# A change to a kernel

A Trainium2 kernel in raw Bass. Each change is traced through the code before it is run; then its result is given, and at the end why.

## The inputs

From the reference program:

~~~python
kernel_name = 'mk_gnn_preln_d1_gnn_r32_4359fb'
_drawn_inputs = setup_inputs
def setup_inputs(seed: int=0):
    np.random.seed(seed)
    _w = jnp.asarray
    def _rec_inputs():
        import jax
        import jax.numpy as jnp
        _gk = jax.random.key(seed)
        x = -0.0003713 + 1 * jax.random.normal(jax.random.fold_in(_gk, 1), (3125, 128), jnp.float32)
        _s = jax.random.randint(jax.random.fold_in(_gk, 2), (25000,), 0, 3125, jnp.int32)
        _d = jax.random.randint(jax.random.fold_in(_gk, 3), (25000,), 0, 3125, jnp.int32)
        _loop = jnp.arange(3125, dtype=jnp.int32)
        src = jnp.concatenate([_s, _d, _loop])
        dst = jnp.concatenate([_d, _s, _loop])
        _o = jnp.argsort(dst, stable=True)
        src = src[_o]
        dst = dst[_o]
        edge_attr_32 = 0.000312547 + 1.00004 * jax.random.normal(jax.random.fold_in(_gk, 11), (53125, 32), jnp.float32)
        return (x, src, dst, edge_attr_32)
    x, src, dst, edge_attr_32 = _rec_inputs()
    def _L0_gnn_setup():
        import jax, jax.numpy as jnp
        import numpy as np
        N = 3125
        E = 15625
        C_IN = 128
        C_OUT = 128
        C_EDGE = 32
        MESSAGE_STEPS = 2
        def _xavier(key, fan_in, fan_out):
            limit = float(np.sqrt(6.0 / (fan_in + fan_out)))
            return jax.random.uniform(key, (fan_in, fan_out), jnp.float32, -limit, limit)
        key = jax.random.key(seed)
        k = jax.random.split(key, 6)
        x = jax.random.normal(k[0], (N, C_IN), jnp.float32)
        edge_index = jax.random.randint(k[1], (2, E), 0, N, jnp.int64)
        edge_attr = jax.random.normal(k[2], (E, C_EDGE), jnp.float32)
        We1 = _xavier(k[3], 2 * C_IN + C_EDGE, C_OUT)
        be1 = jnp.zeros((C_OUT,), jnp.float32)
        We2 = _xavier(k[4], C_OUT, C_OUT)
        be2 = jnp.zeros((C_OUT,), jnp.float32)
        bias = jnp.zeros((C_OUT,), jnp.float32)
        return {'x': x, 'edge_index': edge_index, 'edge_attr': edge_attr, 'We1': We1, 'be1': be1, 'We2': We2, 'be2': be2, 'bias': bias}
    _L0_gnn_all = _L0_gnn_setup()
    _L0_gnn_in = {k: v for k, v in _L0_gnn_all.items() if k in ('We1', 'be1', 'We2', 'be2', 'bias')}
    del _L0_gnn_all
    return {'x': x, 'src': src, 'dst': dst, 'edge_attr_32': edge_attr_32, 'L0_gnn_We1': _L0_gnn_in['We1'], 'L0_gnn_be1': _L0_gnn_in['be1'], 'L0_gnn_We2': _L0_gnn_in['We2'], 'L0_gnn_be2': _L0_gnn_in['be2'], 'L0_gnn_bias': _L0_gnn_in['bias']}
def setup_inputs(seed=0):
    import zlib
    import numpy as np
    out = dict(_drawn_inputs(seed))
    spreads = {'L0_gnn_be1': (0.0, 0.1), 'L0_gnn_be2': (0.0, 0.1), 'L0_gnn_bias': (0.0, 0.1)}
    factors = {}
    for name, (base, spread) in spreads.items():
        noise = np.random.default_rng([zlib.crc32(name.encode()), seed]).standard_normal(out[name].shape)
        drawn = base * np.exp(spread * noise) if base else spread * noise
        out[name] = jnp.asarray(drawn.astype(out[name].dtype))
    for name, factor in factors.items():
        out[name] = (out[name] * factor).astype(out[name].dtype)
    return out
~~~

## The kernel

This version passes the check below. Parts that the changes do not touch are left out, as marked.

~~~python
import concourse.bass as bass
from concourse import mybir
from contextlib import ExitStack
N = 3125
E = 53125
C = 128
CE = 32
STEPS = 2
P = 128
NODE_TILES = -(-N // P)
NP = NODE_TILES * P
TILES = 4
EDGE_GROUP = TILES * P
GROUPS = -(-E // EDGE_GROUP)
EP = GROUPS * EDGE_GROUP
WINDOW = 64
U = 4
ITERS = GROUPS // U
LAG = 3
BY_PE = [1, 1]
PE_GROUP = 2
PARTS = 3
MB = 2
BATCH = 4
BATCHES = [(b, min(BATCH, NODE_TILES - b)) for b in range(0, NODE_TILES, BATCH)]
K_PRE = WINDOW + CE + 1
CHUNK = NP // 8
EPS = 1e-5
LOOP_TILES = ITERS - LAG
TAIL_TILES = NODE_TILES - LOOP_TILES
TURNS = LOOP_TILES + 1
assert GROUPS % U == 0 and NP % 8 == 0 and CHUNK <= 512 and TAIL_TILES == 2 and N + WINDOW <= NP
def gnn_kernel(nc, x, src_groups, dst_groups, dst_row, src_row, group_base, edge_t, we1, be1, we2, be2, bias, p_tab, q_tab, out):
    fp32, bf16, i32, i16 = mybir.dt.float32, mybir.dt.bfloat16, mybir.dt.int32, mybir.dt.int16
    ALU = mybir.AluOpType
    ACT = mybir.ActivationFunctionType
    AX = mybir.AxisListType
# ... lines 38 to 41 left out
    with ctx:
        def sb(name, shape, dt=fp32):
            return ctx.enter_context(nc.sbuf_tensor(name, shape, dt))
        def sem(name):
            return ctx.enter_context(nc.semaphore(name))
# ... lines 47 to 59 left out
        tile_out = sb("tile_out", [P, TAIL_TILES, 2, C])
# ... lines 61 to 73 left out
        lhs = sb("lhs", [K_PRE, U, EDGE_GROUP])
# ... lines 75 to 77 left out
        gath = sb("gath", [P, U, TILES, C])
        act_in = sb("act_in", [P, U, TILES, C])
        onehot = sb("onehot", [P, U, TILES, WINDOW])
        node_ids = sb("node_ids", [P, NODE_TILES, P], i16)
        src_rows = sb("src_rows", [P, max(BY_PE) * P], i32)
        src_rows16 = sb("src_rows16", [P, max(BY_PE) * P], i16)
        src_onehot = sb("src_onehot", [P, max(BY_PE), NODE_TILES, P], bf16)
        p_parts = [sb(f"p_parts{s}", [P, NODE_TILES, PARTS, C], bf16) for s in range(STEPS)]
        rest = [sb(f"rest{k}", [P, BATCH, C]) for k in range(2)]
        dst_f = sb("dst_f", [P, TILES])
        onehot_all = norm[:, :, :].rearrange("p t c -> p (t c)")
        bank = [ctx.enter_context(nc.psum_tensor(f"bank{b}", [P, 512], fp32)) for b in range(8)]
# ... lines 90 to 117 left out
        window_in = [sem(f"window_in{u}") for u in range(U)]
        idx_in = [sem(f"idx_in{u}") for u in range(U)]
        groups_started = sem("groups_started")
        gath_zero = sem("gath_zero")
        ids_ready = sem("ids_ready")
        srcrow_in = sem("srcrow_in")
        src16_ready = sem("src16_ready")
        src_onehot_ready = sem("src_onehot_ready")
        first_parts = sem("first_parts")
        parts_ready = sem("parts_ready")
        gathered = [sem(f"gathered{u}") for u in range(U)]
        picks_built = sem("picks_built")
# ... lines 130 to 132 left out
        relu_done = sem("relu_done")
# ... lines 134 to 145 left out
        updated = sem("updated")
# ... lines 147 to 149 left out
        tile_staged = sem("tile_staged")
        stored = sem("stored")
        marker = sb("marker", [1, 1])
        TABLE_DMAS = [len(BATCHES)] + [TURNS] * (STEPS - 1)
        W_DMAS, T_DMAS = 4 + 2 * U, 2
        block = ctx.enter_context(nc.Block())
        by_dma = [[TILES - (BY_PE[s] if u == PE_GROUP else 0) for u in range(U)] for s in range(STEPS)]
        def rows_before(s, i, u):
            return sum(by_dma[r][u] for r in range(s)) * ITERS + by_dma[s][u] * i
        def outside_flag(eng):
            eng.wait_ge(outside_ready, 1)
            return eng.value_load(outside[0:1, 0:1], min_val=0, max_val=1)
        @block.sync
        def _(sp):
            def load_x(b, t0, n):
                sp.dma_start(x_sb[:, t0:t0 + n, :], x_v[:, t0:t0 + n, :]).then_inc(x_in[b], 16)
            load_x(0, *BATCHES[0])
            sp.dma_start(dst_pt[:, :, :], dst_groups).then_inc(tables_in, 16)
            sp.dma_start(base_all[:, :], group_base.to_broadcast([P, GROUPS])).then_inc(tables_in, 16)
            for b in range(1, len(BATCHES)):
                load_x(b, *BATCHES[b])
            sp.dma_start(w1sd[:, :, :], we1[0:2 * C, :].rearrange("(k p) c -> p k c", k=2)).then_inc(weights_in, 16)
            for u in range(U):
                sp.dma_start(rhs[WINDOW:WINDOW + CE, u, :], we1[2 * C:2 * C + CE, :]).then_inc(weights_in, 16)
                sp.dma_start(rhs[WINDOW + CE:K_PRE, u, :], be1).then_inc(weights_in, 16)
            sp.dma_start(w2[:, :], we2).then_inc(weights_in, 16)
# ... lines 176 to 193 left out
            def load_src_row(s, i, first):
                if not first:
                    sp.wait_ge(src16_ready, s * ITERS + i)
                n = BY_PE[s] * P
                end = (PE_GROUP + 1) * EDGE_GROUP
                sp.dma_start(src_rows[:, 0:n], src_row[bass.ds(i, 1), end - n:end].to_broadcast([P, n])
                             ).then_inc(srcrow_in, 16)
            def load_window(s, i, u):
                base = sp.value_load(base_all[0:1, bass.ds(i * U + u, 1)], min_val=0, max_val=N)
                sp.dma_start(rhs[0:WINDOW, u, :], q_tab[s][bass.ds(base, WINDOW), :]).then_inc(window_in[u], 16)
            def general_group(s, g):
                seq = s * GROUPS + g
                sp.wait_ge(gen_group_done, seq + 1)
                sp.dma_start(src_idx[:, 0, :], src_groups[:, bass.ds(g, 1), :].rearrange("p g j -> p (g j)")
                             ).then_inc(gen_in, 16)
                sp.dma_start(src_idx[:, 1, :], dst_groups[:, bass.ds(g, 1), :].rearrange("p g j -> p (g j)")
                             ).then_inc(gen_in, 16)
                sp.dma_start(lhs[WINDOW:WINDOW + CE, 0, :], edge_t[:, bass.ds(g * EDGE_GROUP, EDGE_GROUP)]
                             ).then_inc(gen_in, 16)
# ... lines 213 to 233 left out
        def _(pool):
            nc.gpsimd.memset(ident[:, :], 0.0).then_inc(ident_zero, 1)
            pool.wait_ge(ident_zero, 1)
            nc.gpsimd.affine_select(out=ident[:, :], in_=ident[:, :], compare_op=ALU.not_equal, fill=1.0, base=0,
                                    pattern=[[-1, P]], channel_multiplier=1).then_inc(ident_ready, 1)
            nc.gpsimd.iota(iota_part[:, :], pattern=[[0, 1]], base=0, channel_multiplier=1,
                           allow_small_or_imprecise_dtypes=True)
            nc.gpsimd.iota(iota_nodes[:, 0:WINDOW], pattern=[[1, WINDOW]], base=0, channel_multiplier=0,
                           allow_small_or_imprecise_dtypes=True)
            nc.gpsimd.memset(eps[:, :], EPS)
            nc.gpsimd.memset(ones[:, :], 1.0).then_inc(consts_ready, 1)
            pool.wait_ge(consts_ready, 1)
            nc.gpsimd.iota(first_node[:, :, :].rearrange("p (i u) j -> p i (u j)", u=U), pattern=[[P, ITERS], [0, U * TILES]],
                           base=-(LAG - 1) * P, channel_multiplier=0, allow_small_or_imprecise_dtypes=True).then_inc(ids_ready, 1)
            pool.wait_ge(ids_ready, 1)
            nc.gpsimd.memset(lhs[WINDOW + CE:K_PRE, :, :], 1.0).then_inc(bias_ready, 1)
            pool.wait_ge(bias_ready, 1)
            nc.gpsimd.memset(gath[:, PE_GROUP, TILES - max(BY_PE):TILES, :], 0.0).then_inc(gath_zero, 1)
            nc.gpsimd.iota(node_ids[:, :, :], pattern=[[P, NODE_TILES], [0, P]], base=0, channel_multiplier=1,
                           allow_small_or_imprecise_dtypes=True).then_inc(ids_ready, 1)
            for s in range(STEPS):
                nc.gpsimd.memset(msgT[s][:, :], 0.0).then_inc(msg_zero, 1)
            def windowed_group(s, i, u, first):
                if not first:
                    pool.wait_ge(sum_done, s * GROUPS + i * U + u - U + 1)
                pool.wait_ge(idx_in[u], 16 * (s * ITERS + i + 1))
                pool.sem_inc(groups_started, 1)
                for j in range(by_dma[s][u]):
                    nc.gpsimd.indirect_dma_start(gath[:, u, j, :], None, p_tab[s],
                                                 bass.IndirectOffsetOnAxis(ap=src_idx[:, u, j:j + 1], axis=0)
                                                 ).then_inc(gathered[u], 16)
            def general_group(s, g):
                seq = s * GROUPS + g
                pool.wait_ge(gen_in, 48 * (seq + 1))
                pool.sem_inc(groups_started, 1)
                for k, tab in enumerate((p_tab[s], q_tab[s])):
                    for j in range(TILES):
                        nc.gpsimd.indirect_dma_start(gath[:, k, j, :], None, tab,
                                                     bass.IndirectOffsetOnAxis(ap=src_idx[:, k, j:j + 1], axis=0)
                                                     ).then_inc(gen_gathered, 16)
            flag = outside_flag(pool)
            pool.wait_ge(gath_zero, 1)
            for s in range(STEPS):
                pool.wait_ge(p_stored[s], 16 * TABLE_DMAS[s])
                with pool.If(flag == 0):
                    for u in range(U):
                        windowed_group(s, 0, u, s == 0)
                    with pool.Fori(1, ITERS) as i:
                        for u in range(U):
                            windowed_group(s, i, u, False)
                with pool.Else():
                    pool.wait_ge(q_stored[s], 16 * TABLE_DMAS[s])
                    if s == 0:
                        nc.gpsimd.iota(iota_nodes[:, :], pattern=[[1, NP]], base=0, channel_multiplier=0,
                                       allow_small_or_imprecise_dtypes=True).then_inc(all_nodes_ready, 1)
                    with pool.Fori(0, GROUPS) as g:
                        general_group(s, g)
        @block.scalar
        def _(act):
            def stage_table(b, t0, n, banks, prod, staged, to):
                act.wait_ge(prod, b + 1)
                nc.scalar.activation(to[:, t0:t0 + n, :],
                                     bank[banks + b % 2][:, 0:n * C].rearrange("p (t c) -> p t c", c=C), ACT.Copy
                                     ).then_inc(staged, 1)
            def store_q(b, t0, n):
                act.wait_ge(q_staged, b + 1)
                act.dma_start(q_v[0][:, t0:t0 + n, :], norm[:, t0:t0 + n, :]).then_inc(q_stored[0], 16)
            def part_first(t0, n):
                nc.scalar.activation(p_parts[0][:, t0:t0 + n, 0, :], stage[:, t0:t0 + n, :], ACT.Copy
                                     ).then_inc(first_parts, 1)
            def root(b, t0, n):
                act.wait_ge(stats_done, b + 1)
                nc.scalar.activation(rstd[:, t0:t0 + n, :], mv[:, t0:t0 + n, 1:2], ACT.Sqrt, bias=eps[:, :]
                                     ).then_inc(std_done, 1)
# ... lines 308 to 328 left out
            store_q(len(BATCHES) - 1, *BATCHES[-1])
            nc.scalar.activation(deg_one[:, :], iota_part[0:2, :].to_broadcast([2, NP]), ACT.Copy).then_inc(deg_ready, 1)
            def relu_group(s, i, u):
                act.wait_ge(sum_done, s * GROUPS + i * U + u + 1)
                nc.scalar.activation(act_in[:, u, :, :], act_in[:, u, :, :], ACT.Relu).then_inc(relu_done, 1)
            def send_tiles(s, t, first, n=1, split=False):
# ... lines 335 to 337 left out
                if s < STEPS - 1:
                    if not first:
                        act.wait_ge(p_stored[s + 1], 16 * t)
                        act.wait_ge(q_stored[s + 1], 16 * t)
                        if split:
                            act.wait_ge(parts_ready, len(BATCHES) + t)
                    nc.scalar.activation(tile_out[:, 0:n, :, :], bank[7][:, 0:n * 2 * C].rearrange(
                        "p (t k c) -> p t k c", t=n, k=2), ACT.Copy).then_inc(tile_staged, 1)
                    act.wait_ge(tile_staged, seq + 1)
                    for k, (tab, is_stored) in enumerate(((p_tab, p_stored), (q_tab, q_stored))):
                        act.dma_start(tab[s + 1][rows, :].rearrange("(t p) c -> p t c", t=n), tile_out[:, 0:n, k, :]
# ... lines 349 to 352 left out
                else:
                    if not first:
                        act.wait_ge(stored, 16 * t)
                    nc.scalar.activation(tile_out[:, 0:n, 0, :], bank[7][:, 0:n * C].rearrange(
                        "p (t c) -> p t c", t=n), ACT.Copy).then_inc(tile_staged, 1)
                    act.wait_ge(tile_staged, seq + 1)
                    act.dma_start(out[rows, :].rearrange("(t p) c -> p t c", t=n), tile_out[:, 0:n, 0, :]
                                  ).then_inc(stored, 16)
            def narrow_src_row(s, i, first):
                turn = s * ITERS + i
                act.wait_ge(srcrow_in, 16 * (turn + 1))
                if not first:
                    act.wait_ge(src_onehot_ready, turn)
                n = BY_PE[s] * P
                nc.scalar.activation(src_rows16[:, 0:n], src_rows[:, 0:n], ACT.Copy).then_inc(src16_ready, 1)
            def windowed_iteration(s, i, tile, first_tile=False, last=False):
                for u in range(U):
                    if u == U - 1 and tile:
                        send_tiles(s, i - LAG, first_tile, split=True)
                    if u == PE_GROUP and not last:
                        narrow_src_row(s, i + 1, False)
                    if u == PE_GROUP and last and s < STEPS - 1:
                        narrow_src_row(s + 1, 0, False)
                    relu_group(s, i, u)
# ... lines 377 to 398 left out
        def _(pe):
            pe.wait_ge(ident_ready, 1)
            pe.wait_ge(consts_ready, 1)
            def project(which, b, t0, n, prod, staged):
                if b >= 2:
                    pe.wait_ge(staged, b - 1)
                for j in range(n):
                    t = t0 + j
                    last = nc.tensor.matmul(bank[2 * which + b % 2][:, j * C:(j + 1) * C],
                                            hT[:, t * P:(t + 1) * P], w1sd[:, which, :], start=True, stop=True)
                last.then_inc(prod, 1)
            def transpose(b, t0, n):
                pe.wait_ge(norm_done, b + 1)
                if b >= 2:
                    pe.wait_ge(hT0_done, b - 1)
                for j in range(n):
                    last = nc.tensor.transpose(bank[4 + b % 2][:, j * P:(j + 1) * P], norm[:, t0 + j, :], ident[:, :])
                last.then_inc(transposed, 1)
            for b, (t0, n) in enumerate(BATCHES):
# ... lines 418 to 420 left out
                if b >= 1:
                    pe.wait_ge(hT0_done, b)
                    project(0, b - 1, *BATCHES[b - 1], p_prod, p_staged)
            pe.wait_ge(hT0_done, len(BATCHES))
            project(0, len(BATCHES) - 1, *BATCHES[-1], p_prod, p_staged)
            pe.wait_ge(extremes_ready, 1)
# ... lines 427 to 430 left out
            def pre_activation(s, i, u, first):
                done = s * GROUPS + i * U + u
                pe.wait_ge(window_in[u], 32 * (s * ITERS + i + 1))
                pe.wait_ge(picks_built, done + 1)
                if not first:
                    pe.wait_ge(sum_done, done - U + 1)
                for j in range(by_dma[s][u]):
                    last = nc.tensor.matmul(bank[u][:, j * C:(j + 1) * C], lhs[:, u, j * P:(j + 1) * P], rhs[:, u, :],
                                            start=True, stop=True)
                if u == PE_GROUP:
                    pe.wait_ge(src_onehot_ready, s * ITERS + i + 1)
                    for m in range(BY_PE[s]):
                        j = TILES - BY_PE[s] + m
                        o = bank[u][:, j * C:(j + 1) * C]
                        nc.tensor.matmul(o, lhs[:, u, j * P:(j + 1) * P], rhs[:, u, :], start=True, stop=False)
                        for t in range(NODE_TILES):
                            for part in range(PARTS):
                                last = nc.tensor.matmul(o, src_onehot[:, m, t, :], p_parts[s][:, t, part, :], start=False,
                                                        stop=(t, part) == (NODE_TILES - 1, PARTS - 1))
                last.then_inc(pre_done, 1)
            def sum_messages(s, seq, u, first):
                pe.wait_ge(sum_onehot_built, seq + 1)
                pe.wait_ge(relu_done, seq + 1)
                if not first:
                    pe.wait_ge(msgs_added, seq - MB + 1)
                m = bank[4 + u % MB]
                for j in range(TILES):
                    last = nc.tensor.matmul(m[:, 0:WINDOW], act_in[:, u, j, :], onehot[:, u, j, :],
                                            start=(j == 0), stop=(j == TILES - 1))
                if s == 0:
                    for j in range(TILES):
                        half = onehot[:, u, j, :].bitcast(bf16).rearrange("p (n two) -> p n two", two=2)[:, :, 1]
                        last = nc.tensor.matmul(m[0:1, WINDOW:2 * WINDOW],
                                                ones[:, :].bitcast(bf16)[:, 1:2], half,
                                                start=(j == 0), stop=(j == TILES - 1))
                last.then_inc(msgs_summed, 1)
            def update_tiles(s, t, first, n=1):
                nodes = bass.ds(t * P, n * P)
                if not first:
                    pe.wait_ge(updated, s * TURNS + t)
                rows = 1 if s < STEPS - 1 else 2
                nc.tensor.matmul(bank[6][:, 0:n * P], w2[:, :], msgT[s][:, nodes], start=True, stop=False)
                nc.tensor.matmul(bank[6][:, 0:n * P], tail_rows[0:rows, :], deg_one[0:rows, nodes],
                                 start=False, stop=True).then_inc(update_prod, 1)
            def finish_tiles(s, t, first, n=1):
                seq = s * TURNS + t
                pe.wait_ge(updated, seq + 1)
                if not first:
                    pe.wait_ge(tile_staged, seq)
                for j in range(n):
                    h = h_tile[:, j * P:(j + 1) * P]
                    if s < STEPS - 1:
                        last = nc.tensor.matmul(bank[7][:, j * 2 * C:(j + 1) * 2 * C], h,
                                                w1sd[:, :, :].rearrange("p k c -> p (k c)"), start=True, stop=True)
                    else:
                        o = bank[7][:, j * C:(j + 1) * C]
                        nc.tensor.matmul(o, h, ident[:, :], start=True, stop=False)
                        last = nc.tensor.matmul(o, ident[:, :],
                                                x_sb[:, bass.ds(t + j, 1), :].rearrange("p t c -> p (t c)"),
                                                start=False, stop=True)
                last.then_inc(tile_prod, 1)
            def windowed_iteration(s, i, first, tile, first_tile=False):
                for u in range(U):
                    if u == U - 1 and tile:
                        pe.wait_ge(msgs_added, s * GROUPS + i * U)
                        update_tiles(s, i - LAG, first_tile and s == 0)
                    if first and u == PE_GROUP:
                        pe.wait_ge(parts_ready, len(BATCHES) + s * TURNS)
                    pre_activation(s, i, u, first and s == 0)
                    if u >= 2 or not first:
                        seq = s * GROUPS + i * U + u - 2
                        sum_messages(s, seq, (u - 2) % U, first and s == 0 and u - 2 < MB)
                if tile:
                    finish_tiles(s, i - LAG, first_tile and s == 0)
            def general_group(s, g):
                seq = s * GROUPS + g
                pe.wait_ge(gen_in, 48 * (seq + 1))
                for j in range(TILES):
                    last = nc.tensor.matmul(bank[0][:, j * C:(j + 1) * C],
                                            lhs[WINDOW:K_PRE, 0, j * P:(j + 1) * P],
                                            rhs[WINDOW:K_PRE, 0, :], start=True, stop=True)
                last.then_inc(gen_pre, 1)
                per_group = TILES * (2 if s == 0 else 1)
                sums_before = g * per_group + (0 if s == 0 else 2 * TILES * GROUPS)
                for j in range(TILES):
                    pe.wait_ge(gen_onehot, seq * TILES + j + 1)
                    for k in range(8):
                        last = nc.tensor.matmul(bank[k][:, 0:CHUNK], act_in[:, 0, j, :],
                                                onehot_all[:, k * CHUNK:(k + 1) * CHUNK], start=True, stop=True)
                    last.then_inc(gen_summed, 1)
                    if s == 0:
                        pe.wait_ge(gen_added, sums_before + 2 * j + 1)
                        for k in range(8):
                            last = nc.tensor.matmul(bank[k][0:1, 0:CHUNK], ones[:, :],
                                                    onehot_all[:, k * CHUNK:(k + 1) * CHUNK], start=True, stop=True)
                        last.then_inc(gen_summed, 1)
            flag = outside_flag(pe)
            pe.wait_ge(bias_ready, 1)
            pe.wait_ge(p_staged, len(BATCHES))
            pe.wait_ge(q_staged, len(BATCHES))
            for s in range(STEPS):
                with pe.If(flag == 0):
                    windowed_iteration(s, 0, True, False)
                    with pe.Fori(1, LAG) as i:
                        windowed_iteration(s, i, False, False)
                    windowed_iteration(s, LAG, False, True, True)
# ... lines 537 to 541 left out
                with pe.Else():
                    with pe.Fori(0, GROUPS) as g:
                        general_group(s, g)
                    pe.wait_ge(step_done, s + 1)
                    update_tiles(s, 0, s == 0)
                    finish_tiles(s, 0, s == 0)
                    with pe.Fori(1, LOOP_TILES) as t:
                        update_tiles(s, t, False)
                        finish_tiles(s, t, False)
                update_tiles(s, LOOP_TILES, False, TAIL_TILES)
                finish_tiles(s, LOOP_TILES, False, TAIL_TILES)
        @block.vector
        def _(dve):
            chain = [0]
            def link(ins):
                chain[0] += 1
                ins.then_inc(dve_chain, 1)
                dve.wait_ge(dve_chain, chain[0])
            def tile_stats(b, t0, n):
                dve.wait_ge(x_in[b], 16)
                for t in range(t0, t0 + n):
                    last = nc.vector.bn_stats(stats[:, t, :], x_sb[:, t, :])
                last.then_inc(stats_link, 1)
            def tile_variance(b, t0, n):
                dve.wait_ge(stats_link, b + 1)
                for t in range(t0, t0 + n):
                    last = nc.vector.bn_aggr(mv[:, t, :], stats[:, t, :])
                last.then_inc(stats_done, 1)
            def invert_std(b, t0, n):
                dve.wait_ge(std_done, b + 1)
                nc.vector.reciprocal(rstd[:, t0:t0 + n, :], rstd[:, t0:t0 + n, :]).then_inc(rstd_ready, 1)
            def normalize(b, t0, n):
                dve.wait_ge(stats_done, b + 1)
                dve.wait_ge(rstd_ready, b + 1)
                for t in range(t0, t0 + n):
                    last = nc.vector.tensor_scalar(norm[:, t, :], x_sb[:, t, :], mv[:, t, 0:1], rstd[:, t, :],
                                                   ALU.subtract, ALU.mult)
                last.then_inc(norm_done, 1)
# ... lines 580 to 606 left out
            dve.wait_ge(outside_sum, 1)
            nc.vector.tensor_scalar(outside[:, :], bank[7][0:1, 0:1], 1.0, None, ALU.min).then_inc(outside_ready, 1)
            def split(parts, src, seq):
                n = src.shape[1]
                r = [rest[k][:, 0:n, :] for k in range(2)]
                out = [parts[:, :, k, :] for k in range(PARTS)]
                nc.vector.tensor_tensor(r[0], src, out[0], ALU.subtract).then_inc(split_link, 1)
                dve.wait_ge(split_link, 2 * seq + 1)
                nc.vector.tensor_scalar(out[1], r[0], 1.0, None, ALU.mult).then_inc(split_link, 1)
                dve.wait_ge(split_link, 2 * seq + 2)
                nc.vector.tensor_tensor(out[2], r[0], out[1], ALU.subtract).then_inc(parts_ready, 1)
            def split_tiles(s, t, n=1):
                dve.wait_ge(first_parts, len(BATCHES) + t + 1)
                dve.wait_ge(parts_ready, len(BATCHES) + t)
                split(p_parts[s + 1][:, bass.ds(t, n), :, :], tile_out[:, 0:n, 0, :],
                      len(BATCHES) + t)
            def build_src_onehot(s, i, first):
                dve.wait_ge(src16_ready, s * ITERS + i + 1)
                for m in range(BY_PE[s]):
                    last = nc.vector.tensor_tensor(
                        src_onehot[:, m, :, :],
                        src_rows16[:, m * P:(m + 1) * P].unsqueeze(1).to_broadcast([P, NODE_TILES, P]),
                        node_ids[:, :, :], ALU.is_equal)
                last.then_inc(src_onehot_ready, 1)
            def build_picks(s, i, u, first):
                k = i * U + u
                done = s * GROUPS + k
                dve.wait_ge(dstrow_in[u], 16 * (s * ITERS + i + 1))
                if not first:
                    dve.wait_ge(pre_done, done - U + 1)
                nc.vector.tensor_scalar(lhs[0:WINDOW, u, :], dst_rows[:, u, :],
                                        window_node[:, bass.ds(k, 1)], None, ALU.is_equal).then_inc(picks_built, 1)
            def build_sum_onehot(s, i, u, first):
                k = i * U + u
                if not first:
                    dve.wait_ge(msgs_summed, s * GROUPS + k - U + 1)
                nc.vector.tensor_tensor(onehot[:, u, :, :],
                                        rel[:, bass.ds(k, 1), :].rearrange("p g j -> p (g j)").unsqueeze(2)
                                        .to_broadcast([P, TILES, WINDOW]),
                                        iota_nodes[:, 0:WINDOW].unsqueeze(1).to_broadcast([P, TILES, WINDOW]),
                                        ALU.is_equal).then_inc(sum_onehot_built, 1)
            def add_gathered(s, seq, it, u, first):
                dve.wait_ge(pre_done, seq + 1)
                dve.wait_ge(gathered[u], 16 * it)
                if not first:
                    dve.wait_ge(msgs_summed, seq - U + 2)
                nc.vector.tensor_tensor(act_in[:, u, :, :].rearrange("p j c -> p (j c)"), bank[u][:, :],
                                        gath[:, u, :, :].rearrange("p j c -> p (j c)"), ALU.add
                                        ).then_inc(sum_done, 1)
            def window_base(k):
                return dve.value_load(base_all[0:1, bass.ds(k, 1)], min_val=0, max_val=N)
            def add_messages(s, base, seq, u, first):
                dve.wait_ge(msgs_summed, seq + 1)
                if not first:
                    dve.wait_ge(msgs_added, seq)
                if s == 0:
                    nc.vector.tensor_tensor(deg_one[0:1, bass.ds(base, WINDOW)], deg_one[0:1, bass.ds(base, WINDOW)],
                                            bank[4 + u % MB][0:1, WINDOW:2 * WINDOW], ALU.add)
                nc.vector.tensor_tensor(msgT[s][:, bass.ds(base, WINDOW)], msgT[s][:, bass.ds(base, WINDOW)],
                                        bank[4 + u % MB][:, 0:WINDOW], ALU.add).then_inc(msgs_added, 1)
            def update_h(s, t, first, n=1):
                seq = s * TURNS + t
                nodes = bass.ds(t * P, n * P)
                h = h_tile[:, 0:n * P]
                dve.wait_ge(update_prod, seq + 1)
                if not first:
                    dve.wait_ge(tile_prod, seq)
                    dve.wait_ge(h_kept, seq if s == 0 else TURNS)
                nc.vector.tensor_tensor(h, hT[:, nodes], bank[6][:, 0:n * P], ALU.add).then_inc(updated, 1)
                if s < STEPS - 1:
                    dve.wait_ge(updated, seq + 1)
                    nc.vector.tensor_scalar(hT[:, nodes], h, 1.0, None, ALU.mult).then_inc(h_kept, 1)
            def windowed_iteration(s, i, first, tile, first_tile=False, last=False):
                for u in range(U):
                    if u < U - 1 or not last:
                        ahead = u + 1
                        build_picks(s, i + ahead // U, ahead % U, first and s == 0 and ahead < U)
                    build_sum_onehot(s, i, u, first and s == 0)
                    if u == U - 1 and tile and not first_tile and s < STEPS - 1:
                        split_tiles(s, i - LAG - 1)
                    if u >= 1 or not first:
                        seq = s * GROUPS + i * U + u - 1
                        it = rows_before(s, i + (u >= 1), (u - 1) % U)
                        add_gathered(s, seq, it, (u - 1) % U, first and s == 0)
                    if u >= 3 or not first:
                        k = i * U + u - 3
                        add_messages(s, window_base(k), s * GROUPS + k, (u - 3) % U, first and s == 0 and u == 3)
                    if u == PE_GROUP + 1 and not last:
                        build_src_onehot(s, i + 1, False)
                    if u == 1 and first and s > 0:
                        split_tiles(s - 1, LOOP_TILES, TAIL_TILES)
                if tile:
                    update_h(s, i - LAG, first_tile and s == 0)
            def general_group(s, g):
                seq = s * GROUPS + g
                dve.wait_ge(gen_pre, seq + 1)
                dve.wait_ge(gen_gathered, 2 * TILES * 16 * (seq + 1))
                nc.vector.tensor_copy(dst_f[:, :], src_idx[:, 1, :])
                a = act_in[:, 0, :, :].rearrange("p j c -> p (j c)")
                glink(nc.vector.tensor_tensor(a, bank[0][:, :], gath[:, 0, :, :].rearrange("p j c -> p (j c)"),
                                              ALU.add), s, g)
                glink(nc.vector.tensor_tensor(a, a, gath[:, 1, :, :].rearrange("p j c -> p (j c)"), ALU.add), s, g)
                glink(nc.vector.tensor_scalar(a, a, 0.0, None, ALU.max), s, g)
                per_group = TILES * (2 if s == 0 else 1)
                sums_before = g * per_group + (0 if s == 0 else 2 * TILES * GROUPS)
                for j in range(TILES):
                    nc.vector.tensor_scalar(onehot_all[:, :], iota_nodes[:, :], dst_f[:, j:j + 1], None,
                                            ALU.is_equal).then_inc(gen_onehot, 1)
                    n = j * (2 if s == 0 else 1)
                    dve.wait_ge(gen_summed, sums_before + n + 1)
                    for k in range(8):
                        m = msgT[s][:, k * CHUNK:(k + 1) * CHUNK]
                        last = nc.vector.tensor_tensor(m, m, bank[k][:, 0:CHUNK], ALU.add)
                    last.then_inc(gen_added, 1)
                    dve.wait_ge(gen_added, sums_before + n + 1)
                    if s == 0:
                        dve.wait_ge(gen_summed, sums_before + n + 2)
                        for k in range(8):
                            d = deg_one[0:1, k * CHUNK:(k + 1) * CHUNK]
                            last = nc.vector.tensor_tensor(d, d, bank[k][0:1, 0:CHUNK], ALU.add)
                        last.then_inc(gen_added, 1)
                        dve.wait_ge(gen_added, sums_before + n + 2)
                nc.vector.memset(marker[:, :], 0.0).then_inc(gen_group_done, 1)
            links = [0]
            def glink(ins, s, g):
                ins.then_inc(gen_link, 1)
                links[0] = links[0] % 3 + 1
                dve.wait_ge(gen_link, 3 * (s * GROUPS + g) + links[0])
            def split_first(batches):
                for b in batches:
                    t0, n = BATCHES[b]
                    dve.wait_ge(first_parts, b + 1)
                    if b >= 1:
                        dve.wait_ge(parts_ready, b)
                    split(p_parts[0][:, t0:t0 + n, :, :], stage[:, t0:t0 + n, :], b)
            flag = outside_flag(dve)
            dve.wait_ge(msg_zero, STEPS)
            for s in range(STEPS):
                with dve.If(flag == 0):
                    if s == 0:
                        dve.wait_ge(gath_zero, 1)
                        split_first(range(0, 3))
                    build_picks(s, 0, 0, s == 0)
                    if s == 0:
                        dve.wait_ge(ids_ready, 2)
                        split_first(range(3, len(BATCHES)))
                        dve.wait_ge(deg_ready, 1)
                    build_src_onehot(s, 0, s == 0)
                    windowed_iteration(s, 0, True, False)
                    with dve.Fori(1, LAG) as i:
                        windowed_iteration(s, i, False, False)
# ... lines 758 to 781 left out
def kernel(x, src, dst, edge_attr_32, L0_gnn_We1, L0_gnn_be1, L0_gnn_We2, L0_gnn_be2, L0_gnn_bias):
# ... lines 783 to 785 left out
    def padded(a, rows, fill=0):
        a = np.asarray(a)
        return np.concatenate([a, np.full((rows - a.shape[0], *a.shape[1:]), fill, a.dtype)])
# ... lines 789 to 803 left out
    args = {k: nc.dram_tensor(k, a.shape, mybir.dt.from_np(a.dtype), kind="ExternalInput").ap()
            for k, a in arrays.items()}
    tables = {k: [nc.dram_tensor(f"{k}{s}", (NP, C), mybir.dt.float32, kind="Internal").ap() for s in range(STEPS)]
              for k in ("p_tab", "q_tab")}
    out = nc.dram_tensor("out", (NP, C), mybir.dt.float32, kind="ExternalOutput").ap()
# ... lines 809 to 811 left out
~~~

## The check

Each version is built for the chip and then run in the instruction-level simulator with its race detector on. The run must end, and the outputs must be finite and agree with the reference within bounds. A version can fail by a data race, a semaphore race, a deadlock, NaN or inf, wrong values, a read of memory that it has not written, or a refusal by the build. The simulator fills memory that was never written with NaN and refuses most reads of bytes that still belong to an earlier tile.

## Change 1, to the kernel above

~~~diff
--- before.py
+++ after.py
@@ -17,7 +17,6 @@
 U = 4
 ITERS = GROUPS // U
 LAG = 3
-BY_PE = [1, 1]
 PE_GROUP = 2
 PARTS = 3
 MB = 2
@@ -79,9 +78,9 @@
         act_in = sb("act_in", [P, U, TILES, C])
         onehot = sb("onehot", [P, U, TILES, WINDOW])
         node_ids = sb("node_ids", [P, NODE_TILES, P], i16)
-        src_rows = sb("src_rows", [P, max(BY_PE) * P], i32)
-        src_rows16 = sb("src_rows16", [P, max(BY_PE) * P], i16)
-        src_onehot = sb("src_onehot", [P, max(BY_PE), NODE_TILES, P], bf16)
+        src_rows = sb("src_rows", [P, P], i32)
+        src_rows16 = sb("src_rows16", [P, P], i16)
+        src_onehot = sb("src_onehot", [P, NODE_TILES, P], bf16)
         p_parts = [sb(f"p_parts{s}", [P, NODE_TILES, PARTS, C], bf16) for s in range(STEPS)]
         rest = [sb(f"rest{k}", [P, BATCH, C]) for k in range(2)]
         dst_f = sb("dst_f", [P, TILES])
@@ -118,11 +117,12 @@
         window_in = [sem(f"window_in{u}") for u in range(U)]
         idx_in = [sem(f"idx_in{u}") for u in range(U)]
         groups_started = sem("groups_started")
-        gath_zero = sem("gath_zero")
         ids_ready = sem("ids_ready")
         srcrow_in = sem("srcrow_in")
         src16_ready = sem("src16_ready")
         src_onehot_ready = sem("src_onehot_ready")
+        rows_fetched = sem("rows_fetched")
+        rows_joined = sem("rows_joined")
         first_parts = sem("first_parts")
         parts_ready = sem("parts_ready")
         gathered = [sem(f"gathered{u}") for u in range(U)]
@@ -153,9 +153,10 @@
         TABLE_DMAS = [len(BATCHES)] + [TURNS] * (STEPS - 1)
         W_DMAS, T_DMAS = 4 + 2 * U, 2
         block = ctx.enter_context(nc.Block())
-        by_dma = [[TILES - (BY_PE[s] if u == PE_GROUP else 0) for u in range(U)] for s in range(STEPS)]
+        by_dma = [TILES - (u == PE_GROUP) for u in range(U)]
+        fetched = bank[4 + MB - 1][:, 2 * WINDOW:2 * WINDOW + PARTS * C]
         def rows_before(s, i, u):
-            return sum(by_dma[r][u] for r in range(s)) * ITERS + by_dma[s][u] * i
+            return by_dma[u] * (s * ITERS + i)
         def outside_flag(eng):
             eng.wait_ge(outside_ready, 1)
             return eng.value_load(outside[0:1, 0:1], min_val=0, max_val=1)
@@ -194,9 +195,8 @@
             def load_src_row(s, i, first):
                 if not first:
                     sp.wait_ge(src16_ready, s * ITERS + i)
-                n = BY_PE[s] * P
                 end = (PE_GROUP + 1) * EDGE_GROUP
-                sp.dma_start(src_rows[:, 0:n], src_row[bass.ds(i, 1), end - n:end].to_broadcast([P, n])
+                sp.dma_start(src_rows[:, :], src_row[bass.ds(i, 1), end - P:end].to_broadcast([P, P])
                              ).then_inc(srcrow_in, 16)
             def load_window(s, i, u):
                 base = sp.value_load(base_all[0:1, bass.ds(i * U + u, 1)], min_val=0, max_val=N)
@@ -248,7 +248,6 @@
             pool.wait_ge(ids_ready, 1)
             nc.gpsimd.memset(lhs[WINDOW + CE:K_PRE, :, :], 1.0).then_inc(bias_ready, 1)
             pool.wait_ge(bias_ready, 1)
-            nc.gpsimd.memset(gath[:, PE_GROUP, TILES - max(BY_PE):TILES, :], 0.0).then_inc(gath_zero, 1)
             nc.gpsimd.iota(node_ids[:, :, :], pattern=[[P, NODE_TILES], [0, P]], base=0, channel_multiplier=1,
                            allow_small_or_imprecise_dtypes=True).then_inc(ids_ready, 1)
             for s in range(STEPS):
@@ -258,7 +257,7 @@
                     pool.wait_ge(sum_done, s * GROUPS + i * U + u - U + 1)
                 pool.wait_ge(idx_in[u], 16 * (s * ITERS + i + 1))
                 pool.sem_inc(groups_started, 1)
-                for j in range(by_dma[s][u]):
+                for j in range(by_dma[u]):
                     nc.gpsimd.indirect_dma_start(gath[:, u, j, :], None, p_tab[s],
                                                  bass.IndirectOffsetOnAxis(ap=src_idx[:, u, j:j + 1], axis=0)
                                                  ).then_inc(gathered[u], 16)
@@ -272,7 +271,6 @@
                                                      bass.IndirectOffsetOnAxis(ap=src_idx[:, k, j:j + 1], axis=0)
                                                      ).then_inc(gen_gathered, 16)
             flag = outside_flag(pool)
-            pool.wait_ge(gath_zero, 1)
             for s in range(STEPS):
                 pool.wait_ge(p_stored[s], 16 * TABLE_DMAS[s])
                 with pool.If(flag == 0):
@@ -363,8 +361,7 @@
                 act.wait_ge(srcrow_in, 16 * (turn + 1))
                 if not first:
                     act.wait_ge(src_onehot_ready, turn)
-                n = BY_PE[s] * P
-                nc.scalar.activation(src_rows16[:, 0:n], src_rows[:, 0:n], ACT.Copy).then_inc(src16_ready, 1)
+                nc.scalar.activation(src_rows16[:, :], src_rows[:, :], ACT.Copy).then_inc(src16_ready, 1)
             def windowed_iteration(s, i, tile, first_tile=False, last=False):
                 for u in range(U):
                     if u == U - 1 and tile:
@@ -434,20 +431,19 @@
                 pe.wait_ge(picks_built, done + 1)
                 if not first:
                     pe.wait_ge(sum_done, done - U + 1)
-                for j in range(by_dma[s][u]):
+                for j in range(TILES):
                     last = nc.tensor.matmul(bank[u][:, j * C:(j + 1) * C], lhs[:, u, j * P:(j + 1) * P], rhs[:, u, :],
                                             start=True, stop=True)
-                if u == PE_GROUP:
-                    pe.wait_ge(src_onehot_ready, s * ITERS + i + 1)
-                    for m in range(BY_PE[s]):
-                        j = TILES - BY_PE[s] + m
-                        o = bank[u][:, j * C:(j + 1) * C]
-                        nc.tensor.matmul(o, lhs[:, u, j * P:(j + 1) * P], rhs[:, u, :], start=True, stop=False)
-                        for t in range(NODE_TILES):
-                            for part in range(PARTS):
-                                last = nc.tensor.matmul(o, src_onehot[:, m, t, :], p_parts[s][:, t, part, :], start=False,
-                                                        stop=(t, part) == (NODE_TILES - 1, PARTS - 1))
                 last.then_inc(pre_done, 1)
+            def fetch_rows(s, i, first):
+                pe.wait_ge(src_onehot_ready, s * ITERS + i + 1)
+                if not first:
+                    pe.wait_ge(rows_joined, s * ITERS + i)
+                for t in range(NODE_TILES):
+                    last = nc.tensor.matmul(fetched, src_onehot[:, t, :],
+                                            p_parts[s][:, t, :, :].rearrange("p k c -> p (k c)"),
+                                            start=(t == 0), stop=(t == NODE_TILES - 1))
+                last.then_inc(rows_fetched, 1)
             def sum_messages(s, seq, u, first):
                 pe.wait_ge(sum_onehot_built, seq + 1)
                 pe.wait_ge(relu_done, seq + 1)
@@ -494,9 +490,11 @@
                     if u == U - 1 and tile:
                         pe.wait_ge(msgs_added, s * GROUPS + i * U)
                         update_tiles(s, i - LAG, first_tile and s == 0)
-                    if first and u == PE_GROUP:
-                        pe.wait_ge(parts_ready, len(BATCHES) + s * TURNS)
                     pre_activation(s, i, u, first and s == 0)
+                    if u == PE_GROUP and not (first and s > 0):
+                        if first:
+                            pe.wait_ge(parts_ready, len(BATCHES))
+                        fetch_rows(s, i, first)
                     if u >= 2 or not first:
                         seq = s * GROUPS + i * U + u - 2
                         sum_messages(s, seq, (u - 2) % U, first and s == 0 and u - 2 < MB)
@@ -530,6 +528,9 @@
             pe.wait_ge(q_staged, len(BATCHES))
             for s in range(STEPS):
                 with pe.If(flag == 0):
+                    if s > 0:
+                        pe.wait_ge(parts_ready, len(BATCHES) + s * TURNS)
+                        fetch_rows(s, 0, False)
                     windowed_iteration(s, 0, True, False)
                     with pe.Fori(1, LAG) as i:
                         windowed_iteration(s, i, False, False)
@@ -620,14 +621,16 @@
                 dve.wait_ge(parts_ready, len(BATCHES) + t)
                 split(p_parts[s + 1][:, bass.ds(t, n), :, :], tile_out[:, 0:n, 0, :],
                       len(BATCHES) + t)
-            def build_src_onehot(s, i, first):
+            def build_src_onehot(s, i):
                 dve.wait_ge(src16_ready, s * ITERS + i + 1)
-                for m in range(BY_PE[s]):
-                    last = nc.vector.tensor_tensor(
-                        src_onehot[:, m, :, :],
-                        src_rows16[:, m * P:(m + 1) * P].unsqueeze(1).to_broadcast([P, NODE_TILES, P]),
-                        node_ids[:, :, :], ALU.is_equal)
-                last.then_inc(src_onehot_ready, 1)
+                nc.vector.tensor_tensor(src_onehot[:, :, :],
+                                        src_rows16[:, :].unsqueeze(1).to_broadcast([P, NODE_TILES, P]),
+                                        node_ids[:, :, :], ALU.is_equal).then_inc(src_onehot_ready, 1)
+            def join_rows(s, i):
+                dve.wait_ge(rows_fetched, s * ITERS + i + 1)
+                nc.vector.tensor_reduce(gath[:, PE_GROUP, TILES - 1, :], fetched.rearrange("p (k c) -> p c k", k=PARTS),
+                                        AX.X, ALU.add).then_inc(rows_joined, 1)
+                dve.wait_ge(rows_joined, s * ITERS + i + 1)
             def build_picks(s, i, u, first):
                 k = i * U + u
                 done = s * GROUPS + k
@@ -687,14 +690,14 @@
                     if u >= 1 or not first:
                         seq = s * GROUPS + i * U + u - 1
                         it = rows_before(s, i + (u >= 1), (u - 1) % U)
+                        if u - 1 == PE_GROUP:
+                            join_rows(s, i)
                         add_gathered(s, seq, it, (u - 1) % U, first and s == 0)
                     if u >= 3 or not first:
                         k = i * U + u - 3
                         add_messages(s, window_base(k), s * GROUPS + k, (u - 3) % U, first and s == 0 and u == 3)
                     if u == PE_GROUP + 1 and not last:
-                        build_src_onehot(s, i + 1, False)
-                    if u == 1 and first and s > 0:
-                        split_tiles(s - 1, LOOP_TILES, TAIL_TILES)
+                        build_src_onehot(s, i + 1)
                 if tile:
                     update_h(s, i - LAG, first_tile and s == 0)
             def general_group(s, g):
@@ -744,14 +747,15 @@
             for s in range(STEPS):
                 with dve.If(flag == 0):
                     if s == 0:
-                        dve.wait_ge(gath_zero, 1)
                         split_first(range(0, 3))
                     build_picks(s, 0, 0, s == 0)
                     if s == 0:
                         dve.wait_ge(ids_ready, 2)
                         split_first(range(3, len(BATCHES)))
                         dve.wait_ge(deg_ready, 1)
-                    build_src_onehot(s, 0, s == 0)
+                    build_src_onehot(s, 0)
+                    if s > 0:
+                        split_tiles(s - 1, LOOP_TILES, TAIL_TILES)
                     windowed_iteration(s, 0, True, False)
                     with dve.Fori(1, LAG) as i:
                         windowed_iteration(s, i, False, False)
~~~

### Trace

**Step 1. The hunks, in order.**
- `BY_PE` removed; one tile of group `PE_GROUP`=2 still goes by TensorE.
- `src_rows`, `src_rows16` become [128,128], `src_onehot` [128,25,128]; the byte sizes are unchanged.
- `gath_zero` removed; `rows_fetched`, `rows_joined` added.
- `by_dma` = [4,4,3,4]; `fetched` = `bank[5][:, 128:512]`; `rows_before` rewritten.
- `load_src_row`: same slice, n=128.
- Pool: the memset of `gath[:, 2, 3, :]` is removed; `by_dma[u]`; the `gath_zero` wait is removed.
- `narrow_src_row`: same slice.
- `pre_activation`: four closed matmuls into `bank[u]`; loses the `src_onehot_ready` wait; new `fetch_rows` into `fetched`.
- PE iteration: `fetch_rows` follows `pre_activation` at u=2; the `parts_ready` wait moves.
- PE step start: for s=1, `fetch_rows(1,0)` before the iteration.
- DVE: `build_src_onehot` simplified; new `join_rows` reduces `fetched` into `gath[:, 2, 3, :]`.
- DVE iteration: `join_rows` before `add_gathered` at u=3; tail `split_tiles` removed.
- DVE step start: `gath_zero` wait removed; tail `split_tiles` moved here.

**Step 2. Constants and shapes.** NODE_TILES=25, GROUPS=104, ITERS=26, LOOP_TILES=23, TURNS=24, len(BATCHES)=7. `rows_before(1,i,2)` was 3·26+3i and is now 3·(26+i), the same number. `fetched` spans columns 128 to 511, 384 fp32, inside one 512-column bank. The moving operand `p k c -> p (k c)` is 3·128=384 contiguous bf16, which matches. The reduce has one PSUM input and an SBUF output on VectorE, both legal.

**Step 3. Who else uses bank 5?** `sum_messages` writes `m = bank[4 + u % MB]`, so groups with u=1 and 3 land in bank 5, columns 0:64 and row 0 of 64:128. `add_messages` reads `bank[4 + u % MB]` on DVE. The columns are disjoint from 128:512. The Trainium skill, "PSUM — Partial Sum Buffer", states that two engines on one bank and quadrant collide even at disjoint columns. All these accesses include quadrant 0, so every PE/DVE pair on bank 5 needs an order.

**Step 4. Program order, with g=4i in step 0.**
PE:
- u=0: pre(g), sum(g−2) to bank 4.
- u=1: pre(g+1), sum(g−1) to bank 5.
- u=2: pre(g+2), fetch(i) to bank 5, sum(g) to bank 4.
- u=3: pre(g+3), sum(g+1) to bank 5.

DVE:
- u=0: picks(g+1), addg(g−1), addm(g−3) from bank 5.
- u=1: picks(g+2), addg(g), addm(g−2) from bank 4.
- u=2: picks(g+3), addg(g+1), addm(g−1) from bank 5.
- u=3: picks(g+4), join(i) from bank 5, addg(g+2), addm(g), `build_src_onehot(i+1)`.

**Step 5. Is fetch(i) ordered with addm(g−1)?** Take i=1, g=4, so addm(3).
- fetch(1) waits `src_onehot_ready` ≥ 2 and `rows_joined` ≥ 1. DVE raises both in iteration 0, u=3, before addm(3).
- pre(6), just ahead, waits `picks_built` ≥ 7 (picks(6), start of DVE u=1) and `sum_done` ≥ 3 (addg(2), iteration 0).
- sum(3), earlier still, waits `relu_done` ≥ 4, `sum_onehot_built` ≥ 4 and `msgs_added` ≥ 3−2+1=2, which is addm(1) at DVE u=0.
- None of these implies addm(3), which raises `msgs_added` to 4 at DVE u=2.
- In the other direction, addm(3) waits `msgs_summed` ≥ 4 (sum(3)) and `msgs_added` ≥ 3. The addg(5) before it waits `pre_done` ≥ 6 (pre(5)) and `msgs_summed` ≥ 5−4+2=3. All of these increments come from PE work issued before fetch(1).
- DVE's first wait on the fetch is `dve.wait_ge(rows_fetched, s * ITERS + i + 1)` in join(1), after addm(3).

So 25 matmuls writing bank 5 and two `tensor_tensor` reads of bank 5 have no order either way. The same holds at i=13 (fetch(13) against addm(51)) and at i=25 (fetch(25) against addm(99)). At i=0 DVE skips `add_messages` for u=2 (`u >= 3 or not first`), so i=1 is the first trip with this pair.

**Step 6. Is join(i) ordered with sum(g+1)?** Take i=0.
- join(0) waits `rows_fetched` ≥ 1 and reads bank 5.
- sum(1) waits `sum_onehot_built` ≥ 2, `relu_done` ≥ 2 (behind addg(1), DVE u=2). It skips the `msgs_added` wait, since u−2=1 < MB.
- pre(3) waits `picks_built` ≥ 4 (DVE u=2).
- Nothing puts join(0) before sum(1), and join(0) has no wait on `msgs_summed`.
- For i=1, sum(5) waits `msgs_added` ≥ 4, which is addm(3), ahead of join(1) in the DVE stream.

This is a second unordered pair on bank 5, a PE write against a DVE read, and it is present from trip 0.

**Step 7. Written-bits.** fetch begins with `start=(t == 0)` and its 25 matmuls are contiguous. Matmuls complete in program order on TensorE, so the `start=True` of sum(g+1) comes after the group closes. Clearing bits leaves data, so addm(g−1) and join(i) lose no bytes this way. The values stay intact at byte level.

**Step 8. Reuse of `fetched` and `src_onehot`.** fetch(i+1) waits `rows_joined` ≥ i+1, which closes the overwrite of `fetched`. `build_src_onehot(i+1)` follows join(i), whose wait on `rows_fetched` ≥ i+1 means fetch(i) has finished reading. That replaces the cover formerly given by `pre_done`.

**Step 9. `gath[:, 2, 3, :]` without the memset.** join(i) writes it, then `dve.wait_ge(rows_joined, s * ITERS + i + 1)` precedes addg(g+2), so the first read finds written data. Pool gathers only j=0..2 for u=2. In step 0 the previous reader, addg(g−2), is covered as follows: pre(g+2) waits `sum_done` ≥ g−1, fetch completes after it, and join waits on the fetch. `general_group` uses only `gath[:, 0]` and `gath[:, 1]`. On Pool, the `node_ids` iota still follows `pool.wait_ge(bias_ready, 1)`.

**Step 10. Step boundary, s=1.** PE waits `parts_ready` ≥ 7+24=31: 7 batch splits, 23 single tiles, 1 tail. The tail split now runs before DVE's iteration and waits `first_parts` ≥ 31, which depends on step 0's tail tiles, already issued by PE. fetch(1,0) waits `src_onehot_ready` ≥ 27 (built just before the split) and `rows_joined` ≥ 26 (join(0,25)). No cycle appears in the printed lines. The loop ends (lines 537–541, 758–781) and part of `send_tiles` are left out.

**Step 11. Forecast.** Shapes, counts and first writes close in steps 2 and 7–10. Bank 5 does not close. The first unordered pair is join(0) reading it against sum(1) writing it, in step 0, trip 0. From trip 1 the long fetch accumulation also overlaps `add_messages` of group g−1. Both gaps exist on every schedule and no printed wait fills them. The bytes are disjoint, so the failure depends on the detector treating a bank conflict as a race, which the check lists. The expected failure is a PSUM bank conflict on bank 5.

Verdict before the run: it fails with a data race (chance of passing: 10 in 100).

### Result

The version failed with a data race.

~~~text
PsumBankConflict: PSUM bank conflict (core 0): PE WRITE(bank5) and the earlier DVE READ(bank5) both use PSUM bank 5, partitions 0-31, and nothing orders them: the earlier instruction is DVE instruction #125 and engine PE is only synchronized with DVE instructions through #122.
Prior Instruction I-2931 : DVE TensorReduce wait:S[rows_fetched]>=1 out=[dt.float32@gath_set+1408:[[2048, 128], [1, 128]]] in=[dt.float32@bank5_set+128:[[512, 128], [1, 128], [128, 3]]] op=AluOpType.add axis=AxisListType.X  update:S[rows_joined]++1
Current Instruction I-1618 :  PE Matmult wait:S[relu_done]>=2 out=[dt.float32@bank5_set:[[512, 128], [1, 64]]] in=[dt.float32@onehot_set+256:[[1024, 128], [1, 64]], dt.float32@act_in_set+512:[[2048, 128], [1, 128]]] start_tensor_calc=True stop_tensor_calc=False tile_size=(128, 128) tile_position=(0, 0) 
~~~

## Trying a fix

Step 6 found this pair: I-2931, the DVE TensorReduce waiting on rows_fetched>=1, is join(0); I-1618, the PE Matmult behind relu_done>=2, is sum(1). The message counts PE's knowledge only through DVE #122, short of #125. Step 5's pair, fetch against addm(g−1), needs its own wait.

~~~diff
--- before.py
+++ after.py
@@ -440,4 +440,5 @@
                 if not first:
                     pe.wait_ge(rows_joined, s * ITERS + i)
+                    pe.wait_ge(msgs_added, s * GROUPS + i * U)
                 for t in range(NODE_TILES):
                     last = nc.tensor.matmul(fetched, src_onehot[:, t, :],
@@ -498,4 +499,6 @@
                     if u >= 2 or not first:
                         seq = s * GROUPS + i * U + u - 2
+                        if u == PE_GROUP + 1:
+                            pe.wait_ge(rows_joined, s * ITERS + i + 1)
                         sum_messages(s, seq, (u - 2) % U, first and s == 0 and u - 2 < MB)
                 if tile:
~~~

Both bank 5 pairs gain an order. join(i) needs fetch(i) and earlier sums, never sum(g+1); addm(g−1) needs sum(g−1), issued before the fetch, so neither wait closes a cycle. The next increments of both semaphores depend on later PE work, so the counts are safe. What remains is the step boundary, where the moved tail split meets left-out lines, and any fault there that the conflict hid. That risk looks small. Chance of passing: 87 in 100.

The patched version passed the check.

The run confirms that the two waits together pass; the patched version was not run on a chip. It cures the fault, since both conflicting pairs now have an order. The wait on `msgs_added` in `fetch_rows` was not tested alone, and the conflict that it closes was never reported. The patch gives up two overlaps on bank 5: `sum_messages` with `join_rows`, and `fetch_rows` with `add_messages`. The change itself stays whole.

## Why change 1 failed

The deciding rule comes from the Trainium skill, "PSUM — Partial Sum Buffer": two engines on one bank and quadrant need an order even at disjoint columns. Before the change `add_messages` was the sole reader of bank 5 in the windowed loop, and the `msgs_added` wait in `sum_messages` covered it. By that page, a chip on which the two overlap ends with status 1004 and the colliding read mostly returns wrong data (not run).

The trace in hindsight. Step 6 decided it, and its counts and those of step 5 recount correctly. Step 5's "All of these increments come from PE work issued before fetch(1)" is false for `msgs_added` ≥ 3, which DVE's own `add_messages` of group 2 raises; the pair stays unordered all the same. Step 7's "The values stay intact at byte level" holds for what clearing the written-bits does, and not for what a reader gets on a chip: by the PSUM page a colliding read mostly returns wrong data. The result settles step 11's doubt: the detector reports a bank conflict at disjoint columns. Step 5's pair follows from the code but was not reported, since the first run stopped earlier. Step 10 rested on left-out lines for the `first_parts` increments and the loop ends, as did the i=13 and i=25 cases in step 5.

To carry over. When a change places a new matmul output in the spare columns of a PSUM bank already in use, list every engine's access to that bank and find a wait for each cross-engine pair that shares a quadrant, in one direction or the other. Disjoint columns within a quadrant do not remove the need.
